# Splitting the hand-over of the sorted edge lists into lanes/codes and sources, and moving the vector engine's dense stage inside the walk's branches

A Trainium2 kernel in raw Bass, reviewed for correctness before it was run.

## The reference

~~~python
import numpy as np
import jax
import jax.numpy as jnp
def _softmax(x, axis=-1):
    return jax.nn.softmax(x, axis=axis)
def _gelu(x):
    return jax.nn.gelu(x, approximate=True)
def _silu(x):
    return jax.nn.silu(x)
def _sigmoid(x):
    return jax.nn.sigmoid(x)
def _layernorm(x, axis=-1, eps=1e-05):
    m = jnp.mean(x, axis=axis, keepdims=True)
    v = jnp.var(x, axis=axis, keepdims=True)
    return (x - m) / jnp.sqrt(v + eps)
def _scatter_add(tgt, idx, src, axis=0):
    return tgt.at[idx].add(src)
def _segment_sum(src, seg, n):
    return jax.ops.segment_sum(src, seg, n)
kernel_name = 'mk_gnn_preln_d1_gnn_r8_a946c1'
def setup_inputs(seed: int=0):
    np.random.seed(seed)
    _w = jnp.asarray
    def _rec_inputs():
        import jax
        import jax.numpy as jnp
        _gk = jax.random.key(seed)
        x = -0.0002117 + 1 * jax.random.normal(jax.random.fold_in(_gk, 1), (12500, 256), jnp.float32)
        _s = jax.random.randint(jax.random.fold_in(_gk, 2), (100000,), 0, 12500, jnp.int32)
        _d = jax.random.randint(jax.random.fold_in(_gk, 3), (100000,), 0, 12500, jnp.int32)
        _loop = jnp.arange(12500, dtype=jnp.int32)
        src = jnp.concatenate([_s, _d, _loop])
        dst = jnp.concatenate([_d, _s, _loop])
        _o = jnp.argsort(dst, stable=True)
        src = src[_o]
        dst = dst[_o]
        return (x, src, dst)
    x, src, dst = _rec_inputs()
    def _L0_gnn_setup():
        import jax, jax.numpy as jnp
        import numpy as np
        N = 12500
        E = 200000
        D = 256
        BN_EPS = 1e-05
        def _batchnorm(x, gamma, beta):
            mu = jnp.mean(x, axis=0)
            var = jnp.var(x, axis=0)
            return (x - mu) * jax.lax.rsqrt(var + BN_EPS) * gamma + beta
        def _gin_conv(x, src, dst, n, W1, b1, gamma, beta, W2, b2):
            agg = jax.ops.segment_sum(x[src], dst, num_segments=n)
            h = x + agg
            h = jax.nn.relu(_batchnorm(h @ W1 + b1, gamma, beta))
            return jax.nn.relu(h @ W2 + b2)
        key = jax.random.key(seed)
        ks = jax.random.split(key, 8)
        x = jax.random.normal(ks[0], (N, D), dtype=jnp.float32)
        edge_index = jax.random.randint(ks[1], (2, E), 0, N, dtype=jnp.int64)
        s = 0.02
        inp = {'x': x, 'edge_index': edge_index, 'g0': jnp.ones((D,), jnp.float32), 'b0': jnp.zeros((D,), jnp.float32), 'W1a': jax.random.normal(ks[2], (D, D), jnp.float32) * s, 'b1a': jnp.zeros((D,), jnp.float32), 'g1': jnp.ones((D,), jnp.float32), 'bt1': jnp.zeros((D,), jnp.float32), 'W1b': jax.random.normal(ks[3], (D, D), jnp.float32) * s, 'b1b': jnp.zeros((D,), jnp.float32), 'W2a': jax.random.normal(ks[4], (D, D), jnp.float32) * s, 'b2a': jnp.zeros((D,), jnp.float32), 'g2': jnp.ones((D,), jnp.float32), 'bt2': jnp.zeros((D,), jnp.float32), 'W2b': jax.random.normal(ks[5], (D, D), jnp.float32) * s, 'b2b': jnp.zeros((D,), jnp.float32)}
        return inp
    _L0_gnn_all = _L0_gnn_setup()
    _L0_gnn_in = {k: v for k, v in _L0_gnn_all.items() if k in ('g0', 'b0', 'W1a', 'b1a', 'g1', 'bt1', 'W1b', 'b1b', 'W2a', 'b2a', 'g2', 'bt2', 'W2b', 'b2b')}
    del _L0_gnn_all
    return {'x': x, 'src': src, 'dst': dst, 'L0_gnn_g0': _L0_gnn_in['g0'], 'L0_gnn_b0': _L0_gnn_in['b0'], 'L0_gnn_W1a': _L0_gnn_in['W1a'], 'L0_gnn_b1a': _L0_gnn_in['b1a'], 'L0_gnn_g1': _L0_gnn_in['g1'], 'L0_gnn_bt1': _L0_gnn_in['bt1'], 'L0_gnn_W1b': _L0_gnn_in['W1b'], 'L0_gnn_b1b': _L0_gnn_in['b1b'], 'L0_gnn_W2a': _L0_gnn_in['W2a'], 'L0_gnn_b2a': _L0_gnn_in['b2a'], 'L0_gnn_g2': _L0_gnn_in['g2'], 'L0_gnn_bt2': _L0_gnn_in['bt2'], 'L0_gnn_W2b': _L0_gnn_in['W2b'], 'L0_gnn_b2b': _L0_gnn_in['b2b']}
def reference(x, src, dst, L0_gnn_g0, L0_gnn_b0, L0_gnn_W1a, L0_gnn_b1a, L0_gnn_g1, L0_gnn_bt1, L0_gnn_W1b, L0_gnn_b1b, L0_gnn_W2a, L0_gnn_b2a, L0_gnn_g2, L0_gnn_bt2, L0_gnn_W2b, L0_gnn_b2b):
    import jax
    import jax.numpy as jnp
    def _L0_gnn_ref(x, edge_index, g0, b0, W1a, b1a, g1, bt1, W1b, b1b, W2a, b2a, g2, bt2, W2b, b2b):
        import jax, jax.numpy as jnp
        import numpy as np
        N = 12500
        E = 200000
        D = 256
        BN_EPS = 1e-05
        def _batchnorm(x, gamma, beta):
            mu = jnp.mean(x, axis=0)
            var = jnp.var(x, axis=0)
            return (x - mu) * jax.lax.rsqrt(var + BN_EPS) * gamma + beta
        def _gin_conv(x, src, dst, n, W1, b1, gamma, beta, W2, b2):
            agg = jax.ops.segment_sum(x[src], dst, num_segments=n)
            h = x + agg
            h = jax.nn.relu(_batchnorm(h @ W1 + b1, gamma, beta))
            return jax.nn.relu(h @ W2 + b2)
        n = x.shape[0]
        src, dst = (edge_index[0], edge_index[1])
        h = _batchnorm(x, g0, b0)
        h = _gin_conv(h, src, dst, n, W1a, b1a, g1, bt1, W1b, b1b)
        h = jax.nn.relu(h)
        h = _gin_conv(h, src, dst, n, W2a, b2a, g2, bt2, W2b, b2b)
        return jax.nn.relu(h)
    edge_index = jnp.stack([src, dst])
    h = jnp.maximum(_layernorm(x, axis=-1), 0.0)
    x = x + _L0_gnn_ref(h, edge_index, L0_gnn_g0, L0_gnn_b0, L0_gnn_W1a, L0_gnn_b1a, L0_gnn_g1, L0_gnn_bt1, L0_gnn_W1b, L0_gnn_b1b, L0_gnn_W2a, L0_gnn_b2a, L0_gnn_g2, L0_gnn_bt2, L0_gnn_W2b, L0_gnn_b2b)
    return x
_drawn_inputs = setup_inputs
def setup_inputs(seed=0):
    import zlib
    import numpy as np
    out = dict(_drawn_inputs(seed))
    spreads = {'L0_gnn_g0': (1.0, 0.2),
     'L0_gnn_b0': (0.0, 0.636),
     'L0_gnn_b1a': (0.0, 2.0),
     'L0_gnn_g1': (1.0, 0.536),
     'L0_gnn_bt1': (0.0, 0.516),
     'L0_gnn_b1b': (0.0, 0.1),
     'L0_gnn_b2a': (0.0, 2.0),
     'L0_gnn_g2': (1.0, 0.2),
     'L0_gnn_bt2': (0.0, 0.532),
     'L0_gnn_b2b': (0.0, 0.1)}
    factors = {}
    for name, (base, spread) in spreads.items():
        noise = np.random.default_rng([zlib.crc32(name.encode()), seed]).standard_normal(out[name].shape)
        drawn = base * np.exp(spread * noise) if base else spread * noise
        out[name] = jnp.asarray(drawn.astype(out[name].dtype))
    for name, factor in factors.items():
        out[name] = (out[name] * factor).astype(out[name].dtype)
    return out
~~~

## The kernel before

This version passed the check below.

Parts that the change does not touch are left out, as marked.

~~~python
import math
from contextlib import ExitStack
from itertools import islice
import concourse.bass as bass
from concourse import mybir
P = 128
N = 12500
D = 256
E = 212500
KC = D // P
LN_EPS = 1e-5
BN_EPS = 1e-5
NB = (N + P - 1) // P
NPAD = NB * P
LAST = N - (NB - 1) * P
CH = 7
NCH = NB // CH
LB = NCH // 2
NPAIR = NB // 2
PB = 4
DP = 260
PITCH = NB + 2
NPOS = P * PITCH
STRIDES = (4, 5)
TABLE = (1 + len(STRIDES)) * NPOS + 8
LR = 2006
NR = (E + LR - 1) // LR
TAIL = E - (NR - 1) * LR
SORT = 2048
GIVEN = 16 * P
RAW = GIVEN // P
ROWS_OF = [4, 4, 3, 3, 2, 2, 1, 1, 1]
T = len(ROWS_OF)
NT = T * NR
PAIRED = {0: (2, 3), 1: (2, 3), 2: (1, 2), 4: (0, 1), 5: (0, 1), 3: (1, 2)}
SAME_ROW = 6
CODED = list(PAIRED) + [SAME_ROW]
HOT_AT = {t: 2 * i for i, t in enumerate(PAIRED)}
FIRST_AT = {0: 12, 1: 13, 2: 14, 3: 15, 6: 16, 7: 17, 8: 18}
UNITS = 19
PRODUCTS = [([(0, FIRST_AT[t])] if t in FIRST_AT else []) + [(d, HOT_AT[t] + i) for i, d in enumerate(PAIRED.get(t, ()))]
            for t in range(T)]
LAST_PAIRED = max(PAIRED) + 1
LAST_CODED = max(CODED) + 1
SINGLE = 7
PAIR = 4
NEXT_ROW = 1
def key_of(code):
    return 2.0 ** (32 * code - 127)
SLOT_OVER = [(2 * P, -key_of(5)), (4 * P, -key_of(2)), (LAST_PAIRED * P, key_of(4)), (LAST_CODED * P, key_of(6))]
SLOT_UNDER = [(2 * P - 1, -key_of(2)), (4 * P - 1, key_of(4))]
UP = 512
PAD_SRC = 1000 * P + P - 1
SRC_CAP = 13500
REMOVED = float(2 ** 22)
DROPPED = float(2 ** 126)
WHOLE = 1.5 * 2 ** 23
LN_VAR_AT = (12, 47)
LN_REST_AT = (20, 50)
NODES_PER_ROW = LR * N / E
NODE_TOL = 60
LEAST = [g * NODES_PER_ROW - NODE_TOL for g in range(NR)]
BLOCK_END = [max(g for g in range(NR) if LEAST[g] < P * (b + 1)) for b in range(NB)]
PAIR_END = [BLOCK_END[2 * q + 1] for q in range(NPAIR)]
PAIRS_AFTER = [[q for q in range(NPAIR) if PAIR_END[q] == g] for g in range(NR)]
BLOCKS_REACHED = [min(NB, int(LEAST[g] + 2 * NODE_TOL) // P + 2) for g in range(NR)]
TWICE = 18
ONLY_PAIRS = range(LAST_PAIRED)
ONLY_SINGLES = range(LAST_PAIRED, T)
STORED_FIRST = 3
COPIES_BESIDE = 5
def tiles_of(layer, g):
    return ONLY_PAIRS if layer and g < TWICE else range(T)
TILES = ([(0, g, t) for g in range(NR) for t in range(T)]
         + [(1, g, t) for g in range(TWICE) for t in ONLY_SINGLES]
         + [(1, g, t) for g in range(NR) for t in tiles_of(1, g)])
NUMBER = {tile: k for k, tile in enumerate(TILES)}
# ... lines 78 to 81 left out
RING = 38
LANDINGS = 24
TILE_AT, TILE_BEFORE = [], []
# ... lines 85 to 95 left out
X_SLOTS = 4
PAIR_EARLY = max(q for q in range(1, NPAIR) if PAIR_END[q - 1] + 4 <= NR - 4)
STATS = NPAIR + 1
LAST_PIECES = [(0, 3), (3, 5), (5, 6), (6, 7)]
AT_ONCE = 4
TAKES = NR * RAW // AT_ONCE
QUARTER = 64
# ... lines 103 to 111 left out
ALU = mybir.AluOpType
ACT = mybir.ActivationFunctionType
def build(nc, x, src, dst, g0, b0, W1a, b1a, g1, bt1, W1b, b1b, W2a, b2a, g2, bt2, W2b, b2b, out):
    tables = [nc.dram_tensor(f"node_rows_{i}", (TABLE, DP), F32, kind="Internal").ap() for i in range(2)]
    layers = [(W1a, b1a, g1, bt1, W1b, b1b), (W2a, b2a, g2, bt2, W2b, b2b)]
    ctx = ExitStack()
    with ctx:
        def sb(name, shape, dt=F32):
            return ctx.enter_context(nc.sbuf_tensor(name, shape, dt))
        def pb(name, shape):
            return ctx.enter_context(nc.psum_tensor(name, shape, F32))
        def sem(name):
            return ctx.enter_context(nc.semaphore(name))
# ... lines 125 to 188 left out
        unread = ([sum_major[:, i, :, :].rearrange("p k f -> p (k f)")[:, 0:D] for i in range(2)]
                  + [lane_all[:, i * D:(i + 1) * D] for i in range(3)] + [code_all[:, i * D:(i + 1) * D] for i in range(2)])
        bn_square, bn_weight = [bn_stats[:, 1, i * NB:(i + 1) * NB].rearrange("p (k q) -> p k q", k=KC) for i in (2, 3)]
        bn_mv = sb("bn_mv", [P, KC, 2])
# ... lines 193 to 205 left out
        pair_ps = tr_ps + mm_ps
        raw_ps = agg_ps + tr_ps + mm_ps + [set_ps, lane_ps]
        x_loaded = [sem(f"x_loaded{i}") for i in range(LB)]
        edges_loaded = sem("edges_loaded")
        consts_loaded = sem("consts_loaded")
        pool_consts = sem("pool_consts")
        pool_setup = sem("pool_setup")
        setup_done = sem("setup_done")
        setup_products = sem("setup_products")
        sort_step = sem("sort_step")
        checks_ready = sem("checks_ready")
        words_ready = sem("words_ready")
        lists_transposed = sem("lists_transposed")
        lists_ready = sem("lists_ready")
        raw_transposed = sem("raw_transposed")
        raw_taken = sem("raw_taken")
        walk_ready = sem("walk_ready")
        ln_summed = sem("ln_summed")
        ln_centred = sem("ln_centred")
        ln_squared = sem("ln_squared")
        bn_summed = sem("bn_summed")
        bn_centred = sem("bn_centred")
        newton_step = sem("newton_step")
        ln_measured = sem("ln_measured")
        ln_scaled = sem("ln_scaled")
# ... lines 231 to 253 left out
        transposed = sem("transposed")
        pair_measured = sem("pair_measured")
        sum_transposed = sem("sum_transposed")
        sum_taken = sem("sum_taken")
        z_done = sem("z_done")
        z_kept = sem("z_kept")
        z_measured = sem("z_measured")
        bn_step = sem("bn_step")
# ... lines 262 to 272 left out
        def half_pair(q, k):
            return acc[:, 2 * q * DP:(2 * q + 2) * DP].rearrange("p (u f) -> p u f", f=DP)[:, :, k * P:(k + 1) * P]
        def half_block(b, k):
            return acc[:, bass.ds(b * DP + k * P, P)]
        def chunk_of(c):
# ... lines 278 to 296 left out
        def by_tile(of, tiles):
            return of[:, :].rearrange("p (g j) -> p j g", j=tiles)
        def bank_tiles(bank):
            return bank[:, :].rearrange("p (j g) -> p j g", g=P)[:, :, 0:NR]
        def places(table, b0, b1):
# ... lines 302 to 319 left out
        EDGE_PIECES = ((0, 96), (96, NR - 1 - 96), (NR - 1, 1))
        EDGE_DMAS = 2 * len(EDGE_PIECES)
        CONST_DMAS = 6 + 8
        SPARE = sum(1 for _ in spare_places(tables[0]))
        COPY_DMAS = [sum(1 for _ in strided_places(tables[0], c * CH, (c + 1) * CH)) for c in range(NCH)]
        FIRST_DMAS = [16 * i * (STORED_FIRST + sum(COPY_DMAS[:STORED_FIRST])) for i in (1, 2)]
        TABLE_DMAS = [16 * (NCH - STORED_FIRST + 2 * SPARE), 16 * (2 * (NCH - STORED_FIRST) - 1 + len(LAST_PIECES) + 2 * SPARE)]
        COPIES_DMAS = [16 * i * sum(COPY_DMAS[STORED_FIRST:]) for i in (1, 2)]
        BN = 4
        POOL_LOADED = 5
        POOL_SETUP = 8
        SETUP_PLACES = 8
        SETUP_LANES = 23
        SRC_LIST = [(agg_ps[0], 0, 0, 4), (agg_ps[1], 0, 4, 8), (tr_ps[0], 0, 8, T)]
        LANE_LIST = [(tr_ps[0], 1, 8, T), (tr_ps[1], 0, 0, 4), (mm_ps[0], 0, 4, 8)]
        CODE_PLACES = [(set_ps, 0), (set_ps, 1), (set_ps, 2), (set_ps, 3), (mm_ps[1], 0), (mm_ps[1], 1), (mm_ps[1], 2)]
# ... lines 336 to 419 left out
        def _(pool):
# ... lines 421 to 436 left out
            pool.wait_ge(pool_consts, 2)
            setup(pool.tensor_scalar(ident[:, :], iota_row[:, 0:P], part_col[:, 0:1], None, ALU.is_equal))
            setup(pool.tensor_scalar(block_starts_next[:, :], block_start[:, 0:NB - 1], float(P), None, ALU.add))
            setup(pool.tensor_scalar(part_place[:, :], part_col[:, :], float(PITCH), None, ALU.mult))
            pool.wait_ge(edges_loaded, 16 * EDGE_DMAS)
            setup(pool.tensor_copy(dst_rows, dst_int))
            setup(pool.tensor_copy(src_rows, src_int))
            assert done == POOL_LOADED
            pool.wait_ge(pool_setup, done)
            setup(pool.tensor_tensor(node_steps, dst_rows[:, 0:LR], dst_rows[:, 1:LR + 1], ALU.subtract))
            setup(pool.tensor_tensor(src_above, src_rows[:, 0:LR], dst_rows[:, 0:LR], ALU.subtract))
            pool.wait_ge(pool_setup, done)
            setup(pool.tensor_tensor(keys[:, 0:LR], node_steps, node_steps, ALU.mult))
            assert done == POOL_SETUP
            pool.wait_ge(walk_ready, 1)
            freed = 0
            def gather(layer, g, t):
                nonlocal freed
                k = NUMBER[layer, g, t]
                before = TILE_BEFORE[k]
                if before is not None and before + 1 > freed:
                    freed = before + 1
                    pool.wait_ge(tiles_done, freed)
                pool.indirect_dma_start(
                    tile_rows(k, 0, ROWS_OF[t] * DP), None, tables[layer][0:NPOS if layer and g < TWICE and t >= LAST_PAIRED else TABLE, :],
                    bass.IndirectOffsetOnAxis(src_all[:, g * T + t:g * T + t + 1], 0)
                ).then_inc(tile_landed[k % LANDINGS], 16)
            for layer in range(2):
# ... lines 465 to 477 left out
        def _(pe):
            pe.sem_inc(y_done, CH)
            pe.sem_inc(sum_transposed, 2)
            pe.wait_ge(setup_done, SETUP_PLACES)
            for of, banks in ((src_rows, raw_ps[0:4]), (dst_rows, raw_ps[4:8])):
                for j in range(RAW):
                    mm = pe.transpose(banks[j // 4][:, (j % 4) * P:(j % 4 + 1) * P], of[:, j * P:(j + 1) * P], ident[:, :])
            mm.then_inc(raw_transposed, 1)
            pe.wait_ge(raw_taken, 1)
            pe.wait_ge(setup_done, SETUP_LANES)
            pe.matmul(agg_ps[0][:, 0:P], ones[:, :], lanes_diag[:, :], start=True, stop=True)
            pe.matmul(agg_ps[0][0:1, P:2 * P], first_block[:, 0:1], ident[:, :], start=True, stop=True
                      ).then_inc(setup_products, 1)
            for b in range(NB):
                pe.wait_ge(h_ready, b // CH + 1)
                for k, bank in enumerate((set_ps, agg_ps[1])):
                    mm = pe.matmul(bank[:, 0:1], half_block(b, k), ones[:, 0:1], start=(b == 0), stop=(b == NB - 1))
            mm.then_inc(bn_summed, 1)
            for q in range(NPAIR):
                if q >= PB:
                    pe.wait_ge(pair_measured, q - PB + 1)
                for u in range(2):
                    for k in range(KC):
                        at_col = (k * 2 + u) * P
                        mm = pe.transpose(pair_ps[q % PB][:, at_col:at_col + P], half_block(2 * q + u, k), ident[:, :])
                mm.then_inc(transposed, 1)
            pe.wait_ge(checks_ready, 1)
            pe.matmul(lane_ps[:, 3 * P:3 * P + 12], ones[:, :], checks[:, :], start=True, stop=True).then_inc(setup_products, 1)
            pe.wait_ge(words_ready, 1)
            pe.wait_ge(pair_measured, NPAIR)
            for of, banks in ((temps[0], SRC_LIST), (temps[1], LANE_LIST)):
                for bank, place, first, end in banks:
                    for j in range(first, end):
                        to = (place + j - first) * P
                        pe.transpose(bank[:, to:to + P], of[:, j * P:(j + 1) * P], ident[:, :])
            for t, (bank, place) in zip(CODED, CODE_PLACES):
                mm = pe.transpose(bank[:, place * P:(place + 1) * P], temps[2][:, t * P:(t + 1) * P], ident[:, :])
            mm.then_inc(lists_transposed, 1)
            def shift_product():
                pe.wait_ge(consts_loaded, 16 * CONST_DMAS)
                pe.wait_ge(bn_step, BN)
                for k in range(KC):
                    mm = pe.matmul(set_ps[0:1, 0:D], bn_shift[:, k:k + 1], w_a[0][:, k, :], start=(k == 0), stop=(k == KC - 1))
                mm.then_inc(setup_products, 1)
            def walk(layer):
                width = D + 1 if layer == 0 else D
                def sum_tile(layer, g, t, bank, hot, start, stop):
                    k = NUMBER[layer, g, t]
                    pe.wait_ge(tile_landed[k % LANDINGS], landed(k))
                    for n, (row, unit) in enumerate(PRODUCTS[t]):
                        mm = pe.matmul(bank[:, 0:width], hot[:, unit * P:(unit + 1) * P], tile_rows(k, row, width),
                                       start=(start and n == 0), stop=(stop and n == len(PRODUCTS[t]) - 1))
                    mm.then_inc(tiles_done, 1)
                def sum_row(g, beside=()):
                    pe.wait_ge(onehot_ready, visit(layer, g) + 1)
# ... lines 533 to 540 left out
                def transpose_sums(q):
                    m = layer * NPAIR + q
                    pe.wait_ge(sum_taken, m + (2 if layer == 0 else 1))
                    for k in range(KC):
                        for u in range(2):
                            mm = pe.transpose(tr_ps[m % 2][:, (2 * k + u) * P:(2 * k + u + 1) * P], half_block(2 * q + u, k), ident[:, :])
                    if layer == 0:
                        for u in range(2):
                            at_ones = (2 * q + u) * DP + D
                            mm = pe.transpose(set_ps[0:1, D + u * P:D + (u + 1) * P], acc[:, at_ones:at_ones + 1], ident[:, :])
                    mm.then_inc(sum_transposed, 1)
                def first_product(q):
                    m = layer * NPAIR + q
                    pe.wait_ge(sum_taken, m + 3)
                    pe.wait_ge(z_kept, m + 1)
                    if layer == 0:
                        pe.wait_ge(setup_done, SETUP_LANES + 1)
                    for o in range(KC):
# ... lines 559 to 563 left out
                        if layer == 0:
                            mm = pe.matmul(to, shift_row[0:1, o * P:(o + 1) * P], degree_row[:, :], start=False,
                                           stop=last, skip_group_check=True)
                    mm.then_inc(z_done, 1)
                def sums_complete(q):
                    pe.wait_ge(sums_added, 2 * (visit(layer, PAIR_END[q]) + 1))
# ... lines 570 to 594 left out
                with pe.If(pe.value_load(is_general[0:1, 0:1], min_val=0, max_val=1) == 1):
                    pe.sem_inc(tiles_done, NT - 1)
                    if layer == 0:
                        shift_product()
                    pe.wait_ge(self_added, (layer + 1) * NB)
                    for q in range(D // QUARTER):
                        wide = QUARTER + (layer == 0 and q == D // QUARTER - 1)
                        first_take = (layer * (D // QUARTER) + q) * TAKES
                        with pe.Fori(0, TAKES) as take:
# ... lines 604 to 606 left out
                            with pe.Fori(0, NB) as i:
                                pe.wait_ge(gen_hot_ready, take * (2 * NB) + i + (first_take * 2 * NB + 1))
                                for j in range(AT_ONCE):
                                    mm = pe.matmul(agg_ps[0][:, j * (QUARTER + 1):j * (QUARTER + 1) + wide],
                                                   gen_hot[:, j * P:(j + 1) * P], acc[:, bass.ds(i * DP + q * QUARTER, wide)],
                                                   start=True, stop=True)
                                mm.then_inc(gen_done, 1)
                            pe.wait_ge(gen_added, take * (2 * NB) + (first_take * 2 * NB + NB))
                            pe.sem_inc(gen_turns, 1)
                            with pe.Fori(0, NB) as i:
                                pe.wait_ge(gen_hot_ready, take * (2 * NB) + i + (first_take * 2 * NB + NB + 1))
                                for j in range(AT_ONCE):
                                    mm = pe.matmul(agg_ps[0][:, 0:wide], gen_hot[:, j * P:(j + 1) * P], gen_rows[:, j, 0:wide],
                                                   start=(j == 0), stop=(j == AT_ONCE - 1))
                                mm.then_inc(gen_done, 1)
                    pe.wait_ge(gen_summed, (layer + 1) * (D // QUARTER))
                    pe.sem_inc(tiles_done, 1)
                    for q in range(NPAIR):
                        transpose_sums(q)
                        first_product(q)
            def second_product(layer):
                for b in range(NB):
                    m = layer * NB + b
                    pe.wait_ge(act_ready, m + 1)
                    pe.wait_ge(y_biased, m + 1)
                    for k in range(KC):
                        mm = pe.matmul(mm_ps[b % 2][:, 0:D], act_major[:, b % CH, k, :], w_b[layer][:, k, :],
                                       start=(k == 0), stop=(k == KC - 1))
                    mm.then_inc(y_done, 1)
            pe.wait_ge(walk_ready, 1)
            for layer in range(2):
                walk(layer)
                second_product(layer)
        @block.scalar
        def _(act):
            act.sem_inc(z_kept, 2)
            act.sem_inc(sum_taken, 2)
            def ln_sums(i, k):
                act.wait_ge(x_loaded[k], i * (32 if k == LB - 1 else 16) + 16)
                act.wait_ge(ln_squared, i * LB + max(k - 1, 0))
                first = (i * LB + k) * CH
                for b in range(first, first + CH):
                    ins = act.activation(unread[b % CH], block_of(b), ACT.Copy, accum_out=ln_sum[:, b:b + 1])
# ... lines 650 to 688 left out
            act.wait_ge(raw_transposed, 1)
            for to, banks in ((src_raw, raw_ps[0:4]), (dst_raw, raw_ps[4:8])):
                for h in range(0, RAW, 4):
                    n = min(4, RAW - h)
                    ins = act.copy(by_tile(to, RAW)[:, h:h + n, :], bank_tiles(banks[h // 4])[:, 0:n, :])
            ins.then_inc(raw_taken, 1)
            ln_root_of(1)
            normalize(1)
            act.wait_ge(bn_summed, 1)
            for k, bank in enumerate((set_ps, agg_ps[1])):
                ins = act.activation(bn_less[:, k:k + 1], bank[:, 0:1], ACT.Copy, scale=-1.0 / N)
            ins.then_inc(bn_centred, 1)
            act.wait_ge(bn_centred, 1)
            for q in range(NPAIR):
                act.wait_ge(transposed, q + 1)
                if q == 0:
                    act.wait_ge(ln_squared, 2 * LB)
                if q >= 3:
                    act.wait_ge(pair_measured, q - 2)
                width = 2 * P if q < NPAIR - 1 else P + LAST
                for k in range(KC):
                    ins = act.activation(unread[2 * (q % 3) + k][:, 0:width], pair_ps[q % PB][:, k * 2 * P:k * 2 * P + width], ACT.Square,
                                         bias=bn_less[:, k:k + 1], accum_out=bn_square[:, k, q:q + 1])
                ins.then_inc(pair_measured, 1)
            act.wait_ge(lists_transposed, 1)
            for to, banks in ((src_all, SRC_LIST), (lane_all, LANE_LIST)):
                for bank, place, first, end in banks:
                    ins = act.copy(by_tile(to, T)[:, first:end, :], bank_tiles(bank)[:, place:place + end - first, :])
            ins.then_inc(lists_ready, 1)
            def add_self(layer):
                width = D + 1 if layer == 0 else D
                act.wait_ge(self_ready, 1)
                act.wait_ge(first_stored, FIRST_DMAS[layer])
                for b in range(NB):
                    if b == STORED_FIRST * CH:
                        act.wait_ge(table_stored, TABLE_DMAS[layer])
                        act.wait_ge(copies_stored, COPIES_DMAS[layer])
                    to = acc[:, b * DP:b * DP + width]
                    act.activation(to, to, ACT.Identity, scale=self_scale[:, 0:1]).then_inc(self_added, 1)
            def dense(layer):
                add_self(layer)
                if layer == 0:
# ... lines 731 to 734 left out
                for b in range(NB):
                    act.wait_ge(y_done, layer * NB + b + 1)
                    for k in range(KC):
                        ins = act.activation(act_major[:, b % CH, k, :], half_block(b, k), ACT.Relu,
                                             bias=bn_shift[:, k:k + 1], scale=bn_scale[:, k:k + 1])
                    ins.then_inc(act_ready, 1)
            dense(0)
            dense(1)
        @block.vector
        def _(dve):
            dve.sem_inc(y_biased, 2)
            def inverse_root(stage, r, half, var, root, before, done):
                if stage == 0:
# ... lines 748 to 916 left out
            place_ints, lane_ints, class_ints = third_ints[:, slots], other_ints[:, slots], temp_ints[3][:, coded]
            row_list, lane_list, code_list = temps[0][:, slots], temps[1][:, slots], temps[2][:, coded]
            apart = temps[3][:, LAST_CODED * P:2 * LAST_CODED * P]
            step(dve.tensor_scalar(place_ints, key_ints[:, slots], 14, 2 ** 14 - 1, ALU.logical_shift_right, ALU.bitwise_and))
            step(dve.tensor_scalar(lane_ints, key_ints[:, slots], 7, P - 1, ALU.logical_shift_right, ALU.bitwise_and))
# ... lines 922 to 942 left out
            step(dve.tensor_scalar(fifths, fifths, -WHOLE, None, ALU.add))
            fourth_row = temps[0][:, paired]
            step(dve.scalar_tensor_tensor(fourth_row, rest_ints, float(NPOS // 4), quarter_ints, ALU.mult, ALU.add))
            after()
            step(dve.tensor_tensor(apart, apart, single, ALU.add))
            fifth_row = keys[:, SORT // 2:SORT // 2 + LAST_PAIRED * P]
            step(dve.scalar_tensor_tensor(fifth_row, fifths, -5.0, place_ints[:, paired], ALU.mult, ALU.add))
            step(dve.tensor_tensor(fourth_row, fourth_row, place_ints[:, paired], ALU.subtract))
            after()
            step(dve.scalar_tensor_tensor(code_list, apart, float(P), temp_ints[2][:, coded], ALU.mult, ALU.add))
            copy_of = other[:, paired]
            step(dve.scalar_tensor_tensor(copy_of, apart[:, paired], -3.0, class_ints[:, paired], ALU.mult, ALU.add))
            step(dve.scalar_tensor_tensor(fifth_row, fifth_row, float(NPOS // 5), fifths, ALU.mult, ALU.add))
            after()
            in_fourth, in_fifth = single[:, paired], apart[:, paired]
            step(dve.tensor_scalar(in_fourth, copy_of, PAIR + 1.0, None, ALU.is_equal))
            step(dve.tensor_scalar(in_fifth, copy_of, PAIR + 2.0, None, ALU.is_equal))
            step(dve.tensor_tensor(fifth_row, fifth_row, place_ints[:, paired], ALU.subtract))
            after()
            step(dve.scalar_tensor_tensor(fourth_row, fourth_row, float(NPOS + UP - UP // 4), in_fourth, ALU.add, ALU.mult))
            step(dve.scalar_tensor_tensor(fifth_row, fifth_row, float(2 * NPOS + UP - UP * (NPOS // 5)), in_fifth, ALU.add, ALU.mult))
            after()
            step(dve.tensor_tensor(fourth_row, fourth_row, fifth_row, ALU.add))
            after()
            step(dve.scalar_tensor_tensor(fourth_row, place_ints[:, paired], -float(UP), fourth_row, ALU.add, ALU.add))
            step(dve.tensor_scalar(temps[0][:, LAST_PAIRED * P:T * P], place_ints[:, LAST_PAIRED * P:T * P], -float(UP), NPOS - 1.0,
                                   ALU.add, ALU.min))
            after()
            dve.sem_inc(words_ready, 1)
            dve.wait_ge(setup_products, 2)
            setup(dve.tensor_scalar(check_sum[:, :], lane_ps[:, 3 * P:3 * P + 12], 0.0, 0.0, ALU.add, ALU.add,
# ... lines 974 to 976 left out
            dve.tensor_scalar(self_scale[:, :], faults[:, :], 0.5, 1.0, ALU.is_lt, ALU.add).then_inc(self_ready, 1)
            dve.wait_ge(lists_transposed, 1)
            for n, (t, (bank, place)) in enumerate(zip(CODED, CODE_PLACES)):
                if n == len(CODED) - 1:
                    dve.wait_ge(lists_ready, 1)
                ins = dve.tensor_scalar(by_tile(code_all, len(CODED))[:, n, :], bank_tiles(bank)[:, place, :],
                                        -float(P * PAIRED.get(t, (0,))[0]), None, ALU.add)
            ins.then_inc(walk_ready, 1)
            def measure(half, n):
                for k in range(KC):
                    ins = dve.bn_stats(bn_stats[:, k, place_of(n) * 6 + 3:place_of(n) * 6 + 9], half(k))
# ... lines 988 to 1016 left out
            def shift_of_h():
                dve.wait_ge(consts_loaded, 16 * CONST_DMAS)
                dve.wait_ge(pair_measured, NPAIR)
                scale_and_shift(0, vec[:, 0, :], vec[:, 1, :])
                dve.wait_ge(setup_products, 3)
# ... lines 1022 to 1070 left out
            def walk(layer):
# ... lines 1072 to 1083 left out
                def take_sums(q):
                    m = layer * NPAIR + q
                    dve.wait_ge(sum_transposed, m + 3)
                    if layer == 0:
# ... lines 1088 to 1094 left out
                def keep_z(q):
                    m = layer * NPAIR + q
                    dve.wait_ge(z_done, m + 1)
                    for k in range(KC):
                        ins = dve.tensor_scalar(half_pair(q, k), mm_ps[m % 2][:, k * 2 * P:(k + 1) * 2 * P].rearrange("p (u f) -> p u f", f=P),
                                                vec[:, 2 + 3 * layer, k:k + 1], None, ALU.add)
                    ins.then_inc(z_kept, 1)
                def measure_kept(q):
                    dve.wait_ge(z_kept, layer * NPAIR + q + 3)
                    if q < NPAIR - 1:
                        return measure(lambda k: half_pair(q, k), q)
                    return measure(lambda k: half_block(NB - 2, k), NPAIR - 1)
                def sum_early():
                    count = float(PAIR_EARLY * 2 * P)
                    dve.wait_ge(bn_early, 4 * layer + 1)
                    dve.memset(bn_stats[:, :, 0:1], count).then_inc(bn_early, 1)
                    for k in range(KC):
                        ins = dve.bn_aggr(bn_stats[:, k, 1:3], bn_stats[:, k, 3 + (STATS - PAIR_EARLY) * 6:3 + STATS * 6])
                    ins.then_inc(bn_early, 1)
                    dve.wait_ge(bn_early, 4 * layer + 3)
                    dve.tensor_scalar(bn_stats[:, :, 2], bn_stats[:, :, 2], count, None, ALU.mult).then_inc(bn_early, 1)
                with dve.If(dve.value_load(is_general[0:1, 0:1], min_val=0, max_val=1) == 0):
                    def pairs(what, g):
                        for q in PAIRS_AFTER[g] if g >= 0 else []:
                            what(q)
                    def measure_early(q):
                        ins = measure_kept(q)
                        if q == PAIR_EARLY - 1:
                            ins.then_inc(bn_early, 1)
                    if layer:
                        for g in range(TWICE):
                            add_sums(g, NUMBER[layer, g, T - 1] + 1, visit(layer, g - TWICE))
                            if g + 2 < TWICE:
                                place_singles(g + 2)
# ... lines 1129 to 1139 left out
                        if g == NR - 4:
                            sum_early()
                    pairs(take_sums, NR - 2)
                    pairs(keep_z, NR - 3)
                    pairs(keep_z, NR - 2)
                    add_row(NR - 1)
                    dve.sem_inc(walks_done, 1)
                    pairs(take_sums, NR - 1)
                    for g in range(NR - 5, NR - 1):
                        pairs(measure_early, g)
                    pairs(keep_z, NR - 1)
                    measure_early(NPAIR - 1)
                with dve.If(dve.value_load(is_general[0:1, 0:1], min_val=0, max_val=1) == 1):
                    if layer == 0:
                        shift_of_h()
                    dve.wait_ge(self_added, (layer + 1) * NB)
                    for i in range(LANDINGS):
                        dve.wait_ge(tile_landed[i], last_landed(layer, i))
                    for q in range(D // QUARTER):
                        wide = QUARTER + (layer == 0 and q == D // QUARTER - 1)
                        quarter = layer * (D // QUARTER) + q
                        if quarter:
                            dve.wait_ge(gen_summed, quarter)
                        dve.memset(rows[:, 0:NB * (QUARTER + 1)], 0.0).then_inc(gen_cols_ready, 1)
                        first_take = quarter * TAKES
                        with dve.Fori(0, TAKES) as take:
# ... lines 1166 to 1171 left out
                            dve.tensor_tensor(gen_diag.rearrange("p (j f) -> p j f", f=P),
                                              ident[:, :].unsqueeze(1).to_broadcast([P, AT_ONCE, P]),
                                              gen_cols[:, 0:AT_ONCE].unsqueeze(2).to_broadcast([P, AT_ONCE, P]),
                                              ALU.mult).then_inc(gen_diag_ready, 1)
                            dve.wait_ge(gen_spread, take + (first_take + 1))
                            dve.sem_inc(gen_turns, 1)
                            with dve.Fori(0, NB) as i:
                                n = take * (2 * NB) + i + first_take * 2 * NB
# ... lines 1180 to 1198 left out
                        to = acc[:, 0:NB * DP].rearrange("p (b f) -> p b f", f=DP)[:, :, q * QUARTER:q * QUARTER + wide]
                        dve.tensor_tensor(to, to, gen_sums[:, :, 0:wide], ALU.add).then_inc(gen_summed, 1)
                    dve.wait_ge(gen_summed, (layer + 1) * (D // QUARTER))
                    dve.sem_inc(walks_done, 1)
                    for q in range(NPAIR):
                        take_sums(q)
                        keep_z(q)
                        if q == PAIR_EARLY - 1:
                            measure_kept(q).then_inc(bn_early, 1)
                            sum_early()
                        else:
                            measure_kept(q)
                dve.wait_ge(z_kept, (layer + 1) * NPAIR + 2)
                measure(lambda k: half_block(NB - 1, k)[:, 0:LAST], NPAIR).then_inc(z_measured, 1)
            def dense(layer):
                dve.wait_ge(z_measured, layer + 1)
                scale_and_shift(layer + 1, vec[:, 3 + 3 * layer, :], vec[:, 4 + 3 * layer, :])
                for b in range(NB):
                    par, c, u = b % 2, b // CH, b % CH
                    if layer == 1 and u == 0:
                        dve.wait_ge(x_again[c % X_SLOTS], 16 * (c // X_SLOTS + 1 + (c == NCH - 1)))
                    dve.wait_ge(y_done, layer * NB + b + 1 + CH)
                    dve.tensor_tensor(pre_relu[:, par, :], mm_ps[par][:, 0:D], bias_b[layer][:, :], ALU.add
                                      ).then_inc(y_biased, 1)
                    dve.wait_ge(y_biased, layer * NB + b + 3)
                    if layer == 0:
                        dve.tensor_scalar(block_of(b), pre_relu[:, par, :], 0.0, None, ALU.max).then_inc(y_out, 1)
                    else:
                        dve.scalar_tensor_tensor(block_of(b), pre_relu[:, par, :], 0.0, x_slot(c % X_SLOTS)[:, u, :],
                                                 ALU.max, ALU.add).then_inc(y_out, 1)
            dve.wait_ge(walk_ready, 1)
            begin_walk(0)
            walk(0)
            dense(0)
            dve.wait_ge(y_out, NB)
            begin_walk(1)
            walk(1)
            dense(1)
_INS = ["x", "src", "dst"] + [f"L0_gnn_{n}" for n in
                              ("g0", "b0", "W1a", "b1a", "g1", "bt1", "W1b", "b1b", "W2a", "b2a", "g2", "bt2", "W2b", "b2b")]
def kernel(**inputs):
    import numpy as np
    import concourse.bacc as bacc
    from concourse.bass_utils import run_bass_kernel_spmd
    nc = bacc.Bacc("TRN2", target_bir_lowering=False, num_devices=1)
    arrays, aps = {}, []
    for name in _INS:
        a = np.ascontiguousarray(inputs[name])
        arrays[f"in_{name}"] = a
        aps.append(nc.dram_tensor(f"in_{name}", a.shape, mybir.dt.from_np(a.dtype), kind="ExternalInput").ap())
    out = nc.dram_tensor("out_0", (N, D), F32, kind="ExternalOutput").ap()
# ... lines 1250 to 1253 left out
~~~

## The change

The lane and code lists are final several vector steps before the source list. A new semaphore `codes_ready` therefore lets the tensor engine transpose them early and lets the vector engine start on one-hots sooner. The source list follows on its own pair of semaphores, `sources_transposed` and `sources_ready`, which the gathers and the tensor engine's walk wait for. On the vector engine, the last statistics and `dense(layer)` move into `finish()`, called at the end of each branch, so that the common path reaches them without first going through another value load and branch.

~~~diff
--- before.py
+++ after.py
@@ -214,8 +214,11 @@
         setup_products = sem("setup_products")
         sort_step = sem("sort_step")
         checks_ready = sem("checks_ready")
         words_ready = sem("words_ready")
+        codes_ready = sem("codes_ready")
+        sources_transposed = sem("sources_transposed")
+        sources_ready = sem("sources_ready")
         lists_transposed = sem("lists_transposed")
         lists_ready = sem("lists_ready")
         raw_transposed = sem("raw_transposed")
         raw_taken = sem("raw_taken")
@@ -448,8 +451,9 @@
             pool.wait_ge(pool_setup, done)
             setup(pool.tensor_tensor(keys[:, 0:LR], node_steps, node_steps, ALU.mult))
             assert done == POOL_SETUP
             pool.wait_ge(walk_ready, 1)
+            pool.wait_ge(sources_ready, 1)
             freed = 0
             def gather(layer, g, t):
                 nonlocal freed
                 k = NUMBER[layer, g, t]
@@ -502,18 +506,22 @@
                         mm = pe.transpose(pair_ps[q % PB][:, at_col:at_col + P], half_block(2 * q + u, k), ident[:, :])
                 mm.then_inc(transposed, 1)
             pe.wait_ge(checks_ready, 1)
             pe.matmul(lane_ps[:, 3 * P:3 * P + 12], ones[:, :], checks[:, :], start=True, stop=True).then_inc(setup_products, 1)
-            pe.wait_ge(words_ready, 1)
-            pe.wait_ge(pair_measured, NPAIR)
-            for of, banks in ((temps[0], SRC_LIST), (temps[1], LANE_LIST)):
+            def transpose_list(of, banks):
                 for bank, place, first, end in banks:
                     for j in range(first, end):
                         to = (place + j - first) * P
-                        pe.transpose(bank[:, to:to + P], of[:, j * P:(j + 1) * P], ident[:, :])
+                        mm = pe.transpose(bank[:, to:to + P], of[:, j * P:(j + 1) * P], ident[:, :])
+                return mm
+            pe.wait_ge(codes_ready, 1)
+            pe.wait_ge(pair_measured, NPAIR)
+            transpose_list(temps[1], LANE_LIST)
             for t, (bank, place) in zip(CODED, CODE_PLACES):
                 mm = pe.transpose(bank[:, place * P:(place + 1) * P], temps[2][:, t * P:(t + 1) * P], ident[:, :])
             mm.then_inc(lists_transposed, 1)
+            pe.wait_ge(words_ready, 1)
+            transpose_list(temps[0], SRC_LIST).then_inc(sources_transposed, 1)
             def shift_product():
                 pe.wait_ge(consts_loaded, 16 * CONST_DMAS)
                 pe.wait_ge(bn_step, BN)
                 for k in range(KC):
@@ -633,8 +641,9 @@
                         mm = pe.matmul(mm_ps[b % 2][:, 0:D], act_major[:, b % CH, k, :], w_b[layer][:, k, :],
                                        start=(k == 0), stop=(k == KC - 1))
                     mm.then_inc(y_done, 1)
             pe.wait_ge(walk_ready, 1)
+            pe.wait_ge(sources_ready, 1)
             for layer in range(2):
                 walk(layer)
                 second_product(layer)
         @block.scalar
@@ -709,13 +718,16 @@
                 for k in range(KC):
                     ins = act.activation(unread[2 * (q % 3) + k][:, 0:width], pair_ps[q % PB][:, k * 2 * P:k * 2 * P + width], ACT.Square,
                                          bias=bn_less[:, k:k + 1], accum_out=bn_square[:, k, q:q + 1])
                 ins.then_inc(pair_measured, 1)
-            act.wait_ge(lists_transposed, 1)
-            for to, banks in ((src_all, SRC_LIST), (lane_all, LANE_LIST)):
+            def take_list(to, banks):
                 for bank, place, first, end in banks:
                     ins = act.copy(by_tile(to, T)[:, first:end, :], bank_tiles(bank)[:, place:place + end - first, :])
-            ins.then_inc(lists_ready, 1)
+                return ins
+            act.wait_ge(lists_transposed, 1)
+            take_list(lane_all, LANE_LIST).then_inc(lists_ready, 1)
+            act.wait_ge(sources_transposed, 1)
+            take_list(src_all, SRC_LIST).then_inc(sources_ready, 1)
             def add_self(layer):
                 width = D + 1 if layer == 0 else D
                 act.wait_ge(self_ready, 1)
                 act.wait_ge(first_stored, FIRST_DMAS[layer])
@@ -953,8 +965,9 @@
             copy_of = other[:, paired]
             step(dve.scalar_tensor_tensor(copy_of, apart[:, paired], -3.0, class_ints[:, paired], ALU.mult, ALU.add))
             step(dve.scalar_tensor_tensor(fifth_row, fifth_row, float(NPOS // 5), fifths, ALU.mult, ALU.add))
             after()
+            dve.sem_inc(codes_ready, 1)
             in_fourth, in_fifth = single[:, paired], apart[:, paired]
             step(dve.tensor_scalar(in_fourth, copy_of, PAIR + 1.0, None, ALU.is_equal))
             step(dve.tensor_scalar(in_fifth, copy_of, PAIR + 2.0, None, ALU.is_equal))
             step(dve.tensor_tensor(fifth_row, fifth_row, place_ints[:, paired], ALU.subtract))
@@ -1112,8 +1125,12 @@
                         ins = dve.bn_aggr(bn_stats[:, k, 1:3], bn_stats[:, k, 3 + (STATS - PAIR_EARLY) * 6:3 + STATS * 6])
                     ins.then_inc(bn_early, 1)
                     dve.wait_ge(bn_early, 4 * layer + 3)
                     dve.tensor_scalar(bn_stats[:, :, 2], bn_stats[:, :, 2], count, None, ALU.mult).then_inc(bn_early, 1)
+                def finish():
+                    dve.wait_ge(z_kept, (layer + 1) * NPAIR + 2)
+                    measure(lambda k: half_block(NB - 1, k)[:, 0:LAST], NPAIR).then_inc(z_measured, 1)
+                    dense(layer)
                 with dve.If(dve.value_load(is_general[0:1, 0:1], min_val=0, max_val=1) == 0):
                     def pairs(what, g):
                         for q in PAIRS_AFTER[g] if g >= 0 else []:
                             what(q)
@@ -1148,8 +1165,9 @@
                     for g in range(NR - 5, NR - 1):
                         pairs(measure_early, g)
                     pairs(keep_z, NR - 1)
                     measure_early(NPAIR - 1)
+                    finish()
                 with dve.If(dve.value_load(is_general[0:1, 0:1], min_val=0, max_val=1) == 1):
                     if layer == 0:
                         shift_of_h()
                     dve.wait_ge(self_added, (layer + 1) * NB)
@@ -1207,10 +1225,9 @@
                             measure_kept(q).then_inc(bn_early, 1)
                             sum_early()
                         else:
                             measure_kept(q)
-                dve.wait_ge(z_kept, (layer + 1) * NPAIR + 2)
-                measure(lambda k: half_block(NB - 1, k)[:, 0:LAST], NPAIR).then_inc(z_measured, 1)
+                    finish()
             def dense(layer):
                 dve.wait_ge(z_measured, layer + 1)
                 scale_and_shift(layer + 1, vec[:, 3 + 3 * layer, :], vec[:, 4 + 3 * layer, :])
                 for b in range(NB):
@@ -1228,13 +1245,11 @@
                                                  ALU.max, ALU.add).then_inc(y_out, 1)
             dve.wait_ge(walk_ready, 1)
             begin_walk(0)
             walk(0)
-            dense(0)
             dve.wait_ge(y_out, NB)
             begin_walk(1)
             walk(1)
-            dense(1)
 _INS = ["x", "src", "dst"] + [f"L0_gnn_{n}" for n in
                               ("g0", "b0", "W1a", "b1a", "g1", "bt1", "W1b", "b1b", "W2a", "b2a", "g2", "bt2", "W2b", "b2b")]
 def kernel(**inputs):
     import numpy as np
~~~

## The check

The check is the build for the chip, then a run in the instruction-level simulator with its race detector on. The run must end, and the outputs must be finite and agree with the reference within bounds. The ways it can end:

A. it passes
B. a data race: two accesses to the same memory (SBUF, PSUM or DRAM) that nothing orders, a PSUM bank conflict among them
C. a semaphore race: a wait that different increments can meet, or an increment or clear that is not ordered with a wait and can change what the wait sees
D. deadlock or hang: instructions wait on each other for ever, whether the build finds the cycle, the simulator stops, or the run times out
E. NaN or inf turns up in an output or on the way
F. wrong values: finite, but they differ from the reference by more than the check allows
G. a read of memory that was never written or still holds another tile's data, or an access out of bounds
H. the build refuses the kernel: no space, an operand or instruction that the hardware rules do not allow, or a check of the builder such as low-precision accumulation
I. the chip stops the program with an error

## The review, before the run

**PSUM banks of the lists (highest risk).** `LANE_LIST` starts with `(tr_ps[0], 1, 8, T)` and `SRC_LIST` ends with `(tr_ps[0], 0, 8, T)`. Lane tile 8 and source tile 8 therefore share one bank, at columns 128:256 and 0:128.

Before the change, every transpose into that bank preceded `lists_transposed`, and ACT read the bank only after it. Now PE raises `lists_transposed` after lanes and codes. It then waits only for `words_ready` and runs `transpose_list(temps[0], SRC_LIST)`, whose ninth transpose writes `tr_ps[0][:, 0:128]`.

ACT, released by `lists_transposed`, reads `tr_ps[0]` place 1 in `take_list(lane_all, LANE_LIST)`. `words_ready` comes from DVE, which raises it before its own wait on `lists_transposed`, so it carries nothing about ACT. PE waits for `lists_ready` nowhere, and only through `walk_ready`, after the source transposes. The PE write and the ACT read are unordered.

The bytes are disjoint, but the Trainium skill's PSUM page says a PE write and a ScalarE read of one bank and quadrant collide even at different columns. It says to guard by bank and quadrant.

In time they probably miss each other: ACT reads this tile first (106 columns) and PE writes it after eight other transposes. No semaphore enforces that. The older layout kept ACT's tiles and DVE's tiles in separate banks, and the visible older code orders cross-engine accesses per bank.

**`temps[0]` against the walk.** `lists_transposed` used to mean PE had read all three lists. DVE now reaches `walk_ready` while PE may still be reading `temps[0]`, and DVE does not wait for `sources_ready` before `begin_walk(0)`. If the one-hot storage reuses sort storage, that is a second race. The allocations are not shown. Pool's writes into the landing ring are covered by its new wait.

**Early reads of `temps[1]` and `temps[2]`.** `codes_ready` follows an `after()` that comes behind the write of `code_list`. The visible later steps write `single`, `apart`, `keys` and `temps[0]`. The place of `single` is not shown; it would matter here only if it lay in `temps[1]` or `temps[2]`. Looks safe.

**Other banks.**
- `tr_ps` and `mm_ps` are free after `pair_measured` reaches `NPAIR`, which PE still waits for.
- ACT reads the `bn_summed` results in `set_ps` and `agg_ps[1]` before its squares, so that wait covers them too.
- `agg_ps` is overwritten only after `words_ready`, as before.
- DVE reads codes from `set_ps` and `mm_ps[1]`, which the source transposes do not touch.
- The walk reuses the banks only after both `walk_ready` and `sources_ready`.

**ACT scratch.** Squares land in `lane_all` and `code_all` through `unread`. `lists_transposed` still follows `pair_measured`, so the list copies come later.

**Semaphore counts.** `codes_ready`, `sources_transposed` and `sources_ready` each get one increment from one engine, and every wait is for 1. PE, ACT and DVE form no cycle: DVE raises `codes_ready` and `words_ready` before waiting for `lists_transposed`, and ACT's lane copy needs only PE's first batch. No hang found.

**`finish()` in both branches.** `is_general` selects exactly one body, so `z_measured`, `y_biased` and `y_out` get the same totals per layer. `dense` is defined before `walk(0)` is called. `scale_and_shift` takes its stage as an argument, which suggests counts independent of how often it is emitted. `dve.wait_ge(y_out, NB)` still precedes `begin_walk(1)`.

**Numerics, shapes and values.** The same lists are copied through the same views with the same dtypes. `src_all` is complete before any gather uses it. No NaN source or bounds change found.

Least trusted place: the source transposes' last tile in `tr_ps[0]`, with no wait for `lists_ready`. The main doubt is whether the detector judges PSUM by bank and order rather than by bytes or by overlap in time.

A 0.31, B 0.58, C 0.02, D 0.03, E 0.01, F 0.02, G 0.01, H 0.01, I 0.01

Forecast: B

## The result

The version failed with a data race.

~~~text
PsumBankConflict: PSUM bank conflict (core 0): PE WRITE(tr_ps0) and the earlier Activation READ(tr_ps0) both use PSUM bank 2, partitions 0-31, and nothing orders them: the earlier instruction is Activation instruction #419 and engine PE is only synchronized with Activation instructions through #418. Two engines may not access one 2048-byte PSUM bank within the same 32-partition quadrant at the same time, reads included and whether or not their bytes overlap (here partitions 0-127 on Activation and 0-127 on PE): the bank is one single-ported RAM per partition and the hardware does not arbitrate. On trn2 the NEFF runs to completion and NRT reports TRAINIUM_NC_ERROR_TYPE_PSUM_COLLISION (NRT_EXEC_COMPLETED_WITH_ERR, code 1004), a colliding read can return corrupted data and a colliding Activation or DVE write is mostly dropped; measured for every pairing of a PE write, an Activation read or write and a DVE read or write in one block, clean across quadrants and across banks. Order the two with a semaphore wait, or put them on different banks. (neuron-cc's scheduler fences such pairs, in a pass concourse does not run; Tile serializes the accesses to each PSUM bank.)
Prior Instruction I-19082 : ACT TensorCopy wait:S[lists_transposed]>=1 out=[dt.float32@lane_all_set+8:[[954, 128], [9, 106]]] in=[dt.float32@tr_ps0_set+128:[[512, 128], [1, 106]]] 
Current Instruction I-8253 :  PE Matmult out=[dt.float32@tr_ps0_set:[[512, 128], [1, 128]]] in=[dt.float32@ident_set:[[128, 128], [1, 128]], dt.float32@rows_set+1024:[[9880, 128], [1, 128]]] start_tensor_calc=True stop_tensor_calc=True is_transpose=True tile_size=(128, 128) tile_position=(0, 0)  update:S[sources_transposed]++1
~~~

## The repair

A later version passed the same check. Against the failing version:

~~~diff
--- before.py
+++ after.py
@@ -514,18 +514,19 @@
                         mm = pe.transpose(bank[:, to:to + P], of[:, j * P:(j + 1) * P], ident[:, :])
                 return mm
             pe.wait_ge(codes_ready, 1)
             pe.wait_ge(pair_measured, NPAIR)
             transpose_list(temps[1], LANE_LIST)
             for t, (bank, place) in zip(CODED, CODE_PLACES):
                 mm = pe.transpose(bank[:, place * P:(place + 1) * P], temps[2][:, t * P:(t + 1) * P], ident[:, :])
             mm.then_inc(lists_transposed, 1)
             pe.wait_ge(words_ready, 1)
+            pe.wait_ge(lists_ready, 1)
             transpose_list(temps[0], SRC_LIST).then_inc(sources_transposed, 1)
             def shift_product():
                 pe.wait_ge(consts_loaded, 16 * CONST_DMAS)
                 pe.wait_ge(bn_step, BN)
                 for k in range(KC):
                     mm = pe.matmul(set_ps[0:1, 0:D], bn_shift[:, k:k + 1], w_a[0][:, k, :], start=(k == 0), stop=(k == KC - 1))
                 mm.then_inc(setup_products, 1)
             def walk(layer):
                 width = D + 1 if layer == 0 else D
~~~

## Why

**The fault.** Two lists share one PSUM bank. `LANE_LIST` begins with `(tr_ps[0], 1, 8, T)` and `SRC_LIST` ends with `(tr_ps[0], 0, 8, T)`. T is 9, so each entry is the single tile 8: lanes at columns 128:256 of `tr_ps[0]`, sources at columns 0:128.

Before the change, PE made all 25 transposes (9 source, 9 lane, 7 code) and only then raised `lists_transposed`. ACT copied no list out of PSUM until PE had finished with all of them.

The change raises `lists_transposed` after 16 transposes, the 9 lanes and 7 codes. PE then runs:

`pe.wait_ge(words_ready, 1)`
`transpose_list(temps[0], SRC_LIST).then_inc(sources_transposed, 1)`

The same increment lets ACT run `take_list(lane_all, LANE_LIST)`, whose first copy reads `tr_ps[0]` at place 1. The only wait between PE's two batches is for `words_ready`. DVE raises that before its own wait for `lists_transposed`, so it says nothing about ACT's list copies. Eight DVE steps separate `codes_ready` from `words_ready`, so `words_ready` may already be up when PE gets there.

**The message.** The prior instruction is ACT's copy from `tr_ps0_set+128`, 106 columns (NR = 106), into `lane_all_set+8` with step 9. That is lane tile 8. The current instruction is a PE transpose from `rows_set+1024` into `tr_ps0_set`. Since 1024 = 8 × 128, it is source tile 8, the ninth and last transpose of `SRC_LIST`, and it carries the increment of `sources_transposed`.

PE is "only synchronized with Activation instructions through #418", and the copy is #419. This fits PE's last wait on ACT being `pe.wait_ge(pair_measured, NPAIR)`, raised by the last squares just before this copy. The bytes differ, but the bank and the quadrants are the same. The detector took the read as the earlier access and still objected, because nothing fixes that order.

**The repair.** One line, `pe.wait_ge(lists_ready, 1)`, stands before the source transposes. ACT attaches `lists_ready` to the last of its three lane copies. The copy from `tr_ps[0]` is the first of the three in ACT's in-order queue, so PE's write now follows it. This is a real ordering, not a way of silencing the check.

The new wait closes no cycle. ACT needs only PE's earlier batch to raise `lists_ready`, and DVE needs neither `sources_transposed` nor `sources_ready` to reach `walk_ready`.

The wait holds all nine source transposes, though only the ninth meets a bank that ACT is reading. Waiting just before that ninth one would be narrower (not run). Moving source tile 8 is no simple way out: the other banks that the code names are filled by list tiles or, like `mm_ps[1]` and `lane_ps`, are read by DVE at this point.

**Lines with no part in it.** These stayed as they were when the check passed: the position of `codes_ready`, the waits for `sources_ready` in Pool and PE, and `finish()` in both branches.

**Not settled.** The run does not show which branch of `is_general` was taken, so the other branch's `finish()` is known only by reading. Nothing shows whether the two accesses would overlap in time on a chip.

## On a chip

Yes, whenever the two accesses overlap in time: the Trainium skill's PSUM page reports that a TensorE write and a ScalarE read of one bank and quadrant, disjoint columns included, raise `PSUM_COLLISION` (status 1004), and that colliding reads mostly return wrong data. Here that could corrupt lane numbers of tile 8 in `lane_all`. If ACT's short copy always finished before the ninth source transpose there would be no harm, but no semaphore in the failing version ensured that.

## The review in hindsight

The review was right and named the very pair that the tool reported. The deciding step was to compare the two bank lists entry by entry and find tile 8 of both in `tr_ps[0]`. It then asked what each PE wait says about ACT: "`words_ready` comes from DVE, which raises it before its own wait on `lists_transposed`, so it carries nothing about ACT." That ruled out an indirect ordering.

Its remaining doubt, whether the detector judges by bank and order or by bytes or timing, is answered by the message: by bank and quadrant, "whether or not their bytes overlap".

Its second suspicion, `temps[0]` against the walk, was rightly left conditional. The message shows `temps[0]` inside `rows_set`, whose 9880 columns equal `RING` × `DP` = 38 × 260. That points to the landing ring, which the review had already found covered by Pool's wait for `sources_ready`. The repaired version passed without any new wait by DVE.

## What to carry to other kernels

When one batch of PE work with one completion semaphore is split in two, list the PSUM banks of each half and look for a bank in both. If the first half's bank is read by another engine while the second half writes it in the same quadrant, the writer needs a wait that covers that read, or a different bank, even where the columns are disjoint. For each wait that stands between the halves, ask which engine raised it and what that engine had itself waited for. A semaphore from a third engine that had not waited for that read, directly or through another engine, does not order the write after it.
